# A change to a kernel

A Trainium2 kernel in Tile. Each change is traced through the code before it is run; then its result is given, and at the end why.

## The inputs

From the reference program:

~~~python
kernel_name = 'mk_seq_preln_d1_jaxref_r4_29c9e0'
_drawn_inputs = setup_inputs
def setup_inputs(seed: int=0):
    np.random.seed(seed)
    _w = jnp.asarray
    def _L0_attn_setup():
        import jax, jax.numpy as jnp
        import numpy as np
        NUM_HEADS = 16
        def _l2_normalize_complex(z):
            n = jnp.sqrt(jnp.sum(jnp.abs(z) ** 2, axis=-1, keepdims=True))
            return z / n
        key = jax.random.key(seed)
        k1, k2, k3, k4 = jax.random.split(key, 4)
        B, S, D = (4, 1024, 512)
        scale = 1.0 / np.sqrt(D)
        return {'x': jax.random.normal(k1, (B, S, D), dtype=jnp.float32), 'W_q': jax.random.normal(k2, (D, D), dtype=jnp.float32) * scale, 'W_kv': jax.random.normal(k3, (D, D), dtype=jnp.float32) * scale, 'W_o': jax.random.normal(k4, (D, D), dtype=jnp.float32) * scale}
    _L0_attn_in = _L0_attn_setup()
    def _L0_ffn_setup():
        import jax, jax.numpy as jnp
        import numpy as np
        B, S, H, I = (1, 64, 512, 1536)
        def _quantized_matmul(x, w, scale):
            wq = w.astype(jnp.float8_e4m3fn).astype(x.dtype)
            y = jnp.einsum('bsi,io->bso', x, wq)
            return y * scale
        key = jax.random.key(seed)
        ks = jax.random.split(key, 7)
        return {'x': jax.random.normal(ks[0], (B, S, H), dtype=jnp.float32), 'gate_w': jax.random.normal(ks[1], (H, I), dtype=jnp.float32) * 0.02, 'up_w': jax.random.normal(ks[2], (H, I), dtype=jnp.float32) * 0.02, 'down_w': jax.random.normal(ks[3], (I, H), dtype=jnp.float32) * 0.02, 'gate_scale': jax.random.uniform(ks[4], (I,), dtype=jnp.float32, minval=0.5, maxval=1.5), 'up_scale': jax.random.uniform(ks[5], (I,), dtype=jnp.float32, minval=0.5, maxval=1.5), 'down_scale': jax.random.uniform(ks[6], (H,), dtype=jnp.float32, minval=0.5, maxval=1.5)}
    _L0_ffn_in = _L0_ffn_setup()
    _d = {'L0_attn_x': _L0_attn_in['x'], 'L0_attn_W_q': _L0_attn_in['W_q'], 'L0_attn_W_kv': _L0_attn_in['W_kv'], 'L0_attn_W_o': _L0_attn_in['W_o'], 'L0_ffn_gate_w': _L0_ffn_in['gate_w'], 'L0_ffn_up_w': _L0_ffn_in['up_w'], 'L0_ffn_down_w': _L0_ffn_in['down_w'], 'L0_ffn_gate_scale': _L0_ffn_in['gate_scale'], 'L0_ffn_up_scale': _L0_ffn_in['up_scale'], 'L0_ffn_down_scale': _L0_ffn_in['down_scale']}
    _x0 = _d['L0_attn_x']
    _d['L0_attn_x'] = jax.random.normal(jax.random.fold_in(jax.random.key(seed), 1), (4, 512, 512), dtype=_x0.dtype)
    del _x0
    return _d
def setup_inputs(seed=0):
    import zlib
    import numpy as np
    out = dict(_drawn_inputs(seed))
    spreads = {}
    factors = {}
    for name, (base, spread) in spreads.items():
        noise = np.random.default_rng([zlib.crc32(name.encode()), seed]).standard_normal(out[name].shape)
        drawn = base * np.exp(spread * noise) if base else spread * noise
        out[name] = jnp.asarray(drawn.astype(out[name].dtype))
    for name, factor in factors.items():
        out[name] = (out[name] * factor).astype(out[name].dtype)
    return out
~~~

## The kernel

This version passes the check below.

~~~python
from contextlib import ExitStack
import concourse.bass as bass
import concourse.tile as tile
from concourse import mybir
from concourse._compat import with_exitstack
F32 = mybir.dt.float32
I32 = mybir.dt.int32
F32R = mybir.dt.float32r
AF = mybir.ActivationFunctionType
ALU = mybir.AluOpType
AX = mybir.AxisListType
PSUM = bass.MemoryType.PSUM
P = 128
HD = 32
HK = HD // 2
EPS = 1e-5
E4M3_MIN_NORMAL = 2.0**-6
E4M3_OVERFLOW = 464.0
ROUNDER = 1.5 * 2.0**20
DOWN = 2.0**-40
HUGE = 3.0e38
@with_exitstack
def tile_fft_attention_then_fp8_ffn(
    ctx: ExitStack,
    tc: tile.TileContext,
    x: bass.AP,
    w_q: bass.AP,
    w_kv: bass.AP,
    w_oT: bass.AP,
    gate_w: bass.AP,
    up_w: bass.AP,
    down_w: bass.AP,
    gate_scale: bass.AP,
    up_scale: bass.AP,
    down_scale: bass.AP,
    tables: bass.AP,
    out: bass.AP,
):
    nc = tc.nc
    B, S, D = x.shape
    FF = gate_w.shape[1]
    H = D // HD
    KC = D // P
    MC = FF // P
    TC = S // P
    NB = FF // S
    ctx.enter_context(tc.manual_schedule())
    const = ctx.enter_context(tc.tile_pool(name="const", bufs=1))
    big = ctx.enter_context(tc.tile_pool(name="big", bufs=6))
    work = ctx.enter_context(tc.tile_pool(name="work", bufs=2))
    ps = ctx.enter_context(tc.tile_pool(name="ps", bufs=2, space=PSUM))
    dram = ctx.enter_context(tc.tile_pool(name="dram", bufs=1, space=bass.MemoryType.DRAM))
    chunks = [(b, c) for b in range(B) for c in range(TC)]
    N = len(chunks)
    tab = const.tile([P, 5, P], F32, name="tab")
    nc.sync.dma_start(tab, tables)
    fwd, inv, tri, ones, ident = (tab[:, i, :] for i in range(5))
    xt = {}
    def load_x(i):
        b, c = chunks[i]
        t = work.tile([P, D], F32, tag="x", name=f"x_{b}_{c}", bufs=6)
        nc.sync.dma_start(t, x[b, c * P : (c + 1) * P, :])
        xt[i] = t
    def big_tile(name, dtype=F32):
        return big.tile([P, KC, D], dtype, tag="big", name=name)
    load_x(0)
    raw = []
    for i, w in enumerate((w_q, w_kv, w_oT)):
        t = big_tile(f"raw{i}")
        nc.sync.dma_start(t, w.rearrange("(k p) n -> p k n", p=P))
        raw.append(t)
        if i < 2:
            load_x(i + 1)
    gus = const.tile([P, 2, MC], F32, name="gus")
    dsc = const.tile([P, D], F32, name="dsc")
    nc.scalar.dma_start(gus[:, 0, :], gate_scale)
    nc.scalar.dma_start(gus[:, 1, :], up_scale)
    nc.scalar.dma_start(dsc, down_scale.partition_broadcast(P))
    nhalf = const.tile([P, 2 * H], F32, name="nhalf")
    nc.gpsimd.memset(nhalf, -0.5)
    tri_r = const.tile([P, P], F32R, name="tri_r")
    ones_r = const.tile([P, P], F32R, name="ones_r")
    nc.vector.tensor_copy(tri_r, tri)
    nc.vector.tensor_copy(ones_r, ones)
    wg = const.tile([P, KC, FF], F32R, name="wg")
    wu = const.tile([P, KC, FF], F32R, name="wu")
    wd = const.tile([P, MC, D], F32R, name="wd")
    y_all = dram.tile([B, TC, P, D], F32, name="y_all")
    wq = big_tile("wq")
    wkv = big_tile("wkv")
    wo = big_tile("wo")
    def fold_in(w, r):
        for i in range(KC):
            pw = ps.tile([P, D], F32, tag="acc", name="pw", bufs=4)
            for j in range(KC):
                nc.tensor.matmul(
                    pw[:, j * P : (j + 1) * P],
                    lhsT=r[:, j, i * P : (i + 1) * P],
                    rhs=fwd,
                    start=True,
                    stop=True,
                )
            nc.scalar.copy(w[:, i, :], pw)
    def fold_out(w, r):
        for j in range(KC):
            pw = ps.tile([P, D], F32, tag="acc", name="pw", bufs=4)
            nc.tensor.matmul(pw, lhsT=inv, rhs=r[:, j, :], start=True, stop=True)
            nc.scalar.copy(w[:, j, :], pw)
    QN = 1024
    QH = QN // D
    units = []
    for n in range(NB):
        for dst, src in ((wg, gate_w), (wu, up_w), (wd, down_w)):
            for k in range(0, KC, QH):
                if src is down_w:
                    to = dst[:, n * KC + k : n * KC + k + QH, :]
                else:
                    to = dst[:, k : k + QH, n * D : (n + 1) * D]
                units.append((to, src, n, k))
    staged = {}
    quant = {}
    def load_unit(u):
        _, src, n, k = units[u]
        if k == 0:
            t = big_tile("rawf")
            if src is down_w:
                rows = src[n * KC * P : (n + 1) * KC * P, :]
            else:
                rows = src[:, n * D : (n + 1) * D]
            nc.sync.dma_start(t, rows.rearrange("(k p) n -> p k n", p=P))
            staged[u] = staged[u + 1] = t
    def quant_abs(u):
        if u >= len(units):
            return
        k = units[u][3]
        w = staged[u][:, k : k + QH, :]
        a = work.tile([P, QH, D], F32, tag="qa", name=f"qa_{u}")
        nc.scalar.activation(a, w, AF.Abs, scale=DOWN)
        quant[u] = (w, a)
    def quant_step(u):
        if u not in quant:
            return
        w, a = quant[u]
        m = work.tile([P, QH, D], F32, tag="qm", name=f"qm_{u}", bufs=1)
        nc.vector.tensor_scalar(
            m.bitcast(I32), a.bitcast(I32), 0x7F800000, None, ALU.bitwise_and
        )
        nc.gpsimd.tensor_scalar(a, a, -E4M3_OVERFLOW * DOWN, HUGE, ALU.add, ALU.mult)
        quant[u] = (w, a, m)
    def quant_floor(u):
        if u in quant:
            _, a, m = quant[u]
            nc.vector.scalar_tensor_tensor(m, a, E4M3_MIN_NORMAL * DOWN, m, ALU.max, ALU.max)
    def quant_round(u):
        if u in quant:
            w, a, m = quant.pop(u)
            nc.vector.scalar_tensor_tensor(a, m, ROUNDER / DOWN, w, ALU.mult, ALU.add)
            nc.vector.scalar_tensor_tensor(
                units[u][0], m, -ROUNDER / DOWN, a, ALU.mult, ALU.add
            )
    def stats(src, name):
        st = work.tile([P, 6], F32, tag="st6", name=f"st_{name}")
        nc.vector.bn_stats(st, src)
        mv = work.tile([P, 2], F32, tag="mv", name=f"mv_{name}", bufs=3)
        nc.vector.bn_aggr(mv, st)
        rstd = work.tile([P, 1], F32, tag="rstd", name=f"rstd_{name}", bufs=3)
        nc.gpsimd.tensor_scalar(rstd, mv[:, 1:2], EPS, None, ALU.add)
        nc.gpsimd.tensor_tensor(rstd, rstd, nhalf[:, 0:1], ALU.pow)
        return mv, rstd
    def normed(src, mv_rstd, name):
        mv, rstd = mv_rstd
        xn = work.tile([P, D], F32, tag="xn", name=f"xn_{name}")
        nc.vector.tensor_scalar(xn, src, mv[:, 0:1], rstd, ALU.subtract, ALU.mult)
        return xn
    def transpose(src, name):
        pt = ps.tile([P, KC, P], F32, tag="tp", name=f"pt_{name}")
        for k in range(KC):
            nc.tensor.transpose(pt[:, k, :], src[:, k * P : (k + 1) * P], ident)
        return pt
    def heads(t):
        return t.rearrange("p (h f) -> p h f", f=HD)
    st_x, xns, xnTs, pqs, sss, rns, qns, kns, sums, cums, qvs, qvTs, pos = (
        {} for _ in range(13)
    )
    def nm(i):
        return "%d_%d" % chunks[i]
    def x_stats(i):
        st_x[i] = stats(xt[i], f"a{nm(i)}")
    def x_norm(i):
        xns[i] = normed(xt[i], st_x.pop(i), f"a{nm(i)}")
    def x_transpose(i):
        pt = transpose(xns.pop(i), f"a{nm(i)}")
        xnTs[i] = work.tile([P, KC, P], F32, tag="T", name=f"xnT_{nm(i)}", bufs=3)
        nc.scalar.copy(xnTs[i], pt)
    def spectrum(i, j):
        if j == 0:
            pqs[i] = []
            sss[i] = work.tile([P, 2, H], F32, tag="ss", name=f"ss_{nm(i)}")
        pq = ps.tile([P, D], F32, tag="acc", name=f"pq{j}_{nm(i)}", bufs=4)
        w = (wq, wkv)[j]
        for k in range(KC):
            nc.tensor.matmul(
                pq, lhsT=xnTs[i][:, k, :], rhs=w[:, k, :], start=k == 0, stop=k == KC - 1
            )
        pqs[i].append(pq)
    def squares(i, j):
        sq = work.tile([P, D], F32, tag="tmp", name=f"sq{j}_{nm(i)}", bufs=3)
        nc.scalar.activation(sq, pqs[i][j], AF.Square)
        nc.vector.tensor_reduce(sss[i][:, j, :], heads(sq), AX.X, ALU.add)
    def norms(i):
        rns[i] = work.tile([P, 2, H], F32, tag="rn", name=f"rn_{nm(i)}")
        nc.gpsimd.tensor_tensor(
            rns[i].rearrange("p a h -> p (a h)"),
            sss.pop(i).rearrange("p a h -> p (a h)"),
            nhalf,
            ALU.pow,
        )
    def scaled(i, j, t):
        nc.vector.tensor_tensor(
            heads(t),
            heads(pqs[i][j]),
            rns[i][:, j, :].unsqueeze(2).to_broadcast([P, H, HD]),
            ALU.mult,
        )
    def k_scaled(i):
        kn = work.tile([P, D], F32, tag="kn", name=f"kn_{nm(i)}", bufs=3)
        scaled(i, 1, kn)
        kh = work.tile([P, D], F32R, tag="kh", name=f"kh_{nm(i)}", bufs=3)
        kl = work.tile([P, D], F32R, tag="kl", name=f"kl_{nm(i)}", bufs=3)
        nc.scalar.copy(kh, kn)
        kns[i] = (kn, kh, kl)
    def k_low(i):
        kn, kh, kl = kns[i]
        nc.vector.tensor_tensor(kl, kn, kh.bitcast(F32), ALU.subtract)
    def q_scaled(i):
        qns[i] = work.tile([P, D], F32, tag="qn", name=f"qn_{nm(i)}")
        scaled(i, 0, qns[i])
    def k_sum(i):
        c = chunks[i][1]
        if c == 0:
            sums[i + 1] = kns[i]
        elif c + 1 < TC:
            s = work.tile([P, D], F32, tag="ksum", name=f"ksum_{nm(i)}")
            nc.gpsimd.tensor_tensor(s, sums[i][0], kns[i][0], ALU.add)
            sh = work.tile([P, D], F32R, tag="sh", name=f"sh_{nm(i)}")
            sl = work.tile([P, D], F32R, tag="sl", name=f"sl_{nm(i)}")
            nc.scalar.copy(sh, s)
            sums[i + 1] = (s, sh, sl)
    def k_sum_low(i):
        if 0 < chunks[i][1] < TC - 1:
            s, sh, sl = sums[i + 1]
            nc.vector.tensor_tensor(sl, s, sh.bitcast(F32), ALU.subtract)
    def running(i):
        cum = ps.tile([P, D], F32, tag="b", name=f"cum_{nm(i)}")
        parts = [(tri_r, v) for v in kns[i][1:]]
        if chunks[i][1] > 0:
            parts = [(ones_r, v) for v in sums[i][1:]] + parts
        for n, (w, v) in enumerate(parts):
            nc.tensor.matmul(cum, lhsT=w, rhs=v, start=n == 0, stop=n == len(parts) - 1)
        cums[i] = cum
    def products(i):
        qn, cum = qns.pop(i), cums.pop(i)
        qv = work.tile([P, D], F32, tag="qv", name=f"qv_{nm(i)}")
        cross = work.tile([P, D], F32, tag="tmp", name=f"cross_{nm(i)}", bufs=3)
        qh, ch, vh, xh = heads(qn), heads(cum), heads(qv), heads(cross)
        nc.vector.tensor_tensor(qv, qn, cum, ALU.mult)
        nc.vector.tensor_tensor(xh[:, :, :HK], qh[:, :, :HK], ch[:, :, HK:], ALU.mult)
        nc.vector.tensor_tensor(xh[:, :, HK:], qh[:, :, HK:], ch[:, :, :HK], ALU.mult)
        nc.gpsimd.tensor_tensor(
            vh[:, :, 1:HK], vh[:, :, 1:HK], vh[:, :, HK + 1 :], ALU.subtract
        )
        nc.gpsimd.tensor_tensor(
            vh[:, :, HK + 1 :], xh[:, :, 1:HK], xh[:, :, HK + 1 :], ALU.add
        )
        qvs[i] = qv
    def v_transpose(i):
        pt = transpose(qvs.pop(i), f"v{nm(i)}")
        qvTs[i] = work.tile([P, KC, P], F32, tag="T", name=f"qvT_{nm(i)}", bufs=3)
        nc.scalar.copy(qvTs[i], pt)
    def project(i):
        po = ps.tile([P, D], F32, tag="b", name=f"po_{nm(i)}")
        qvT = qvTs.pop(i)
        for k in range(KC):
            nc.tensor.matmul(
                po, lhsT=qvT[:, k, :], rhs=wo[:, k, :], start=k == 0, stop=k == KC - 1
            )
        pos[i] = po
    def finish(i):
        b, c = chunks[i]
        y = xt.pop(i)
        nc.vector.tensor_tensor(y, pos.pop(i), y, ALU.add)
        nc.sync.dma_start(y_all[b, c], y)
    ys, yhs, yls, st_y = {}, {}, {}, {}
    def load_y(b):
        ys[b] = big_tile(f"ys_{b}")
        nc.sync.dma_start(ys[b], y_all[b].rearrange("c p d -> p c d"))
    def y_stats(b, c):
        st_y[b, c] = stats(ys[b][:, c, :], f"f{b}_{c}")
    def y_norm(b, c):
        if c == 0:
            yhs[b] = big_tile(f"yh_{b}", F32R)
            yls[b] = big_tile(f"yl_{b}", F32R)
        xns["y", b, c] = normed(ys[b][:, c, :], st_y.pop((b, c)), f"f{b}_{c}")
    def y_transpose(b, c):
        pt = transpose(xns.pop(("y", b, c)), f"f{b}_{c}")
        s = slice(c * P, (c + 1) * P)
        hi, lo = yhs[b][:, :, s], yls[b][:, :, s]
        nc.scalar.copy(hi, pt)
        nc.vector.tensor_tensor(lo, pt, hi.bitcast(F32), ALU.subtract)
    def ffn(b, between):
        yh, yl = yhs.pop(b), yls.pop(b)
        y = ys.pop(b)
        fused = {}
        pd = []
        for m in range(MC + 1):
            if m < MC:
                pgu = []
                for j, w in enumerate((wg, wu)):
                    p = ps.tile([P, S], F32, tag="b", name=f"gu{j}_{b}_{m}")
                    for k in range(KC):
                        for v in (yh, yl):
                            nc.tensor.matmul(
                                p,
                                lhsT=w[:, k, m * P : (m + 1) * P],
                                rhs=v[:, k, :],
                                start=k == 0 and v is yh,
                                stop=k == KC - 1 and v is yl,
                            )
                    pgu.append(p)
                g = work.tile([P, S], F32, tag="tmp", name=f"g_{b}_{m}", bufs=3)
                nc.scalar.activation(g, pgu[0], AF.Silu, scale=gus[:, 0, m : m + 1])
                f = work.tile([P, S], F32, tag="qn", name=f"f_{b}_{m}")
                nc.vector.scalar_tensor_tensor(
                    f, pgu[1], gus[:, 1, m : m + 1], g, ALU.mult, ALU.mult
                )
                fh = work.tile([P, S], F32R, tag="kh", name=f"fh_{b}_{m}", bufs=3)
                fl = work.tile([P, S], F32R, tag="kl", name=f"fl_{b}_{m}", bufs=3)
                nc.scalar.copy(fh, f)
                between(m, 0)
                nc.vector.tensor_tensor(fl, f, fh.bitcast(F32), ALU.subtract)
                fused[m] = (fh, fl)
            if m > 0:
                for c in range(TC):
                    if m == 1:
                        pd.append(ps.tile([P, D], F32, tag="acc", name=f"pd_{b}_{c}", bufs=4))
                    for v in fused[m - 1]:
                        nc.tensor.matmul(
                            pd[c],
                            lhsT=v[:, c * P : (c + 1) * P],
                            rhs=wd[:, m - 1, :],
                            start=m == 1 and v is fused[m - 1][0],
                            stop=m == MC and v is fused[m - 1][1],
                        )
            between(m, 1)
        for c in range(TC):
            o = work.tile([P, D], F32, tag="qv", name=f"o_{b}_{c}")
            nc.vector.tensor_tensor(o, pd[c], dsc, ALU.mult)
            nc.gpsimd.tensor_tensor(o, o, y[:, c, :], ALU.add)
            nc.sync.dma_start(out[b, c * P : (c + 1) * P, :], o)
    U1 = 12
    def at(f, i, *more):
        if 0 <= i < N:
            f(i, *more)
    for i in range(2):
        x_stats(i)
        x_norm(i)
    x_transpose(0)
    fold_in(wq, raw[0])
    fold_in(wkv, raw[1])
    for i in range(N + 3):
        u = i - 1
        at(spectrum, i, 0)
        if i == 0:
            fold_out(wo, raw[2])
        if i < U1:
            load_unit(i)
        at(x_stats, i + 2)
        if i == N - 3:
            load_y(0)
        yc = i - (N - 2)
        if 0 <= yc < TC:
            y_stats(0, yc)
        at(finish, i - 3)
        at(load_x, i + 3)
        at(k_scaled, i - 1)
        at(k_sum, i - 1)
        at(q_scaled, i - 1)
        at(k_low, i - 1)
        if u < U1:
            quant_step(u)
        at(squares, i, 0)
        at(spectrum, i, 1)
        at(k_sum_low, i - 1)
        if u < U1:
            quant_floor(u)
        at(squares, i, 1)
        at(norms, i)
        at(v_transpose, i - 2)
        at(x_norm, i + 2)
        if 0 <= yc < TC:
            y_norm(0, yc)
        at(running, i - 1)
        at(products, i - 1)
        at(project, i - 2)
        at(x_transpose, i + 1)
        if 0 <= yc < TC:
            y_transpose(0, yc)
        if u < U1:
            quant_round(u)
        if u + 1 < U1:
            quant_abs(u + 1)
    for b in range(B):
        def between(m, part, b=b):
            if b == 0:
                u = U1 + m
                if part == 0 and u < len(units):
                    if m == 0:
                        load_unit(u)
                        quant_abs(u)
                    quant_step(u)
                    quant_floor(u)
                elif part == 1 and u < len(units):
                    if u + 1 < len(units):
                        load_unit(u + 1)
                        quant_abs(u + 1)
                    quant_round(u)
            if b + 1 < B:
                c = m - (MC - TC)
                if m == MC - TC - 2 and part == 0:
                    load_y(b + 1)
                if 0 <= c < TC:
                    if part == 0:
                        y_stats(b + 1, c)
                    else:
                        y_norm(b + 1, c)
                        y_transpose(b + 1, c)
        ffn(b, between)
def _tables():
    import numpy as np
    n = np.arange(HD)[:, None]
    k = np.arange(1, HK)[None, :]
    a = 2.0 * np.pi * ((n * k) % HD) / HD
    one, alt = np.ones((HD, 1)), 1.0 - 2.0 * (n % 2)
    rt = 1.0 / np.sqrt(HD)
    fwd = np.concatenate([one * rt, np.cos(a) / 4, alt * rt, np.sin(a) / 4], axis=1)
    inv = np.concatenate([one, np.cos(a), alt, np.sin(a)], axis=1) / HD
    t = np.zeros((P, 5, P), np.float32)
    t[:, 0] = np.kron(np.eye(P // HD), fwd)
    t[:, 1] = np.kron(np.eye(P // HD), inv)
    t[:, 2] = np.triu(np.ones((P, P)))
    t[:, 3] = 1.0
    t[:, 4] = np.eye(P)
    return t
def kernel(**inputs):
    import numpy as np
    import concourse.bacc as bacc
    from concourse.bass_utils import run_bass_kernel_spmd
    def chunked(v):
        return np.ascontiguousarray(np.asarray(v).reshape(-1, P).T)
    given = {k: np.asarray(v) for k, v in inputs.items()}
    sent = {
        "x": given["L0_attn_x"],
        "w_q": given["L0_attn_W_q"],
        "w_kv": given["L0_attn_W_kv"],
        "w_oT": given["L0_attn_W_o"].T,
        "gate_w": given["L0_ffn_gate_w"],
        "up_w": given["L0_ffn_up_w"],
        "down_w": given["L0_ffn_down_w"],
        "gate_scale": chunked(given["L0_ffn_gate_scale"]),
        "up_scale": chunked(given["L0_ffn_up_scale"]),
        "down_scale": given["L0_ffn_down_scale"],
        "tables": _tables(),
    }
    nc = bacc.Bacc("TRN2", target_bir_lowering=False, num_devices=1)
    arrays, args = {}, []
    for name, a in sent.items():
        a = np.ascontiguousarray(a)
        arrays[f"in_{name}"] = a
        args.append(
            nc.dram_tensor(f"in_{name}", a.shape, mybir.dt.from_np(a.dtype), kind="ExternalInput").ap()
        )
    args.append(nc.dram_tensor("out_0", given["L0_attn_x"].shape, F32, kind="ExternalOutput").ap())
    with tile.TileContext(nc) as tc:
        tile_fft_attention_then_fp8_ffn(tc, *args)
    r = run_bass_kernel_spmd(nc, [arrays], core_ids=[0])
    return r.results[0]["out_0"]
~~~

## The check

Each version is built for the chip and then run in the instruction-level simulator with its race detector on. The run must end, and the outputs must be finite and agree with the reference within bounds. A version can fail by a data race, a semaphore race, a deadlock, NaN or inf, wrong values, a read of memory that it has not written, or a refusal by the build. The simulator fills memory that was never written with NaN and refuses most reads of bytes that still belong to an earlier tile. Tile gives a tile its slot at its first write; tiles of one tag take their slots in the order in which the code first writes them, while other ready work may be reordered; a deadlock over slots is found when the kernel is built.

## Change 1, to the kernel above

~~~diff
--- before.py
+++ after.py
@@ -159,17 +159,17 @@
                 units[u][0], m, -ROUNDER / DOWN, a, ALU.mult, ALU.add
             )
     def stats(src, name):
-        st = work.tile([P, 6], F32, tag="st6", name=f"st_{name}")
+        st = work.tile([P, 6], F32, tag="st6", name=f"st_{name}", bufs=3)
         nc.vector.bn_stats(st, src)
-        mv = work.tile([P, 2], F32, tag="mv", name=f"mv_{name}", bufs=3)
+        mv = work.tile([P, 2], F32, tag="mv", name=f"mv_{name}", bufs=5)
         nc.vector.bn_aggr(mv, st)
-        rstd = work.tile([P, 1], F32, tag="rstd", name=f"rstd_{name}", bufs=3)
+        rstd = work.tile([P, 1], F32, tag="rstd", name=f"rstd_{name}", bufs=5)
         nc.gpsimd.tensor_scalar(rstd, mv[:, 1:2], EPS, None, ALU.add)
         nc.gpsimd.tensor_tensor(rstd, rstd, nhalf[:, 0:1], ALU.pow)
         return mv, rstd
     def normed(src, mv_rstd, name):
         mv, rstd = mv_rstd
-        xn = work.tile([P, D], F32, tag="xn", name=f"xn_{name}")
+        xn = work.tile([P, D], F32, tag="xn", name=f"xn_{name}", bufs=3)
         nc.vector.tensor_scalar(xn, src, mv[:, 0:1], rstd, ALU.subtract, ALU.mult)
         return xn
     def transpose(src, name):
@@ -307,7 +307,7 @@
         hi, lo = yhs[b][:, :, s], yls[b][:, :, s]
         nc.scalar.copy(hi, pt)
         nc.vector.tensor_tensor(lo, pt, hi.bitcast(F32), ALU.subtract)
-    def ffn(b, between):
+    def ffn(b, on_pe, behind):
         yh, yl = yhs.pop(b), yls.pop(b)
         y = ys.pop(b)
         fused = {}
@@ -336,9 +336,9 @@
                 fh = work.tile([P, S], F32R, tag="kh", name=f"fh_{b}_{m}", bufs=3)
                 fl = work.tile([P, S], F32R, tag="kl", name=f"fl_{b}_{m}", bufs=3)
                 nc.scalar.copy(fh, f)
-                between(m, 0)
                 nc.vector.tensor_tensor(fl, f, fh.bitcast(F32), ALU.subtract)
                 fused[m] = (fh, fl)
+                on_pe(m)
             if m > 0:
                 for c in range(TC):
                     if m == 1:
@@ -351,9 +351,10 @@
                             start=m == 1 and v is fused[m - 1][0],
                             stop=m == MC and v is fused[m - 1][1],
                         )
-            between(m, 1)
+            if m < MC:
+                behind(m)
         for c in range(TC):
-            o = work.tile([P, D], F32, tag="qv", name=f"o_{b}_{c}")
+            o = work.tile([P, D], F32, tag="x", name=f"o_{b}_{c}", bufs=6)
             nc.vector.tensor_tensor(o, pd[c], dsc, ALU.mult)
             nc.gpsimd.tensor_tensor(o, o, y[:, c, :], ALU.add)
             nc.sync.dma_start(out[b, c * P : (c + 1) * P, :], o)
@@ -367,19 +368,18 @@
     x_transpose(0)
     fold_in(wq, raw[0])
     fold_in(wkv, raw[1])
-    for i in range(N + 3):
+    Y0 = N - TC
+    for i in range(N):
         u = i - 1
+        yc = 2 * (i - Y0)
         at(spectrum, i, 0)
         if i == 0:
             fold_out(wo, raw[2])
         if i < U1:
             load_unit(i)
         at(x_stats, i + 2)
-        if i == N - 3:
+        if i == Y0 - 2:
             load_y(0)
-        yc = i - (N - 2)
-        if 0 <= yc < TC:
-            y_stats(0, yc)
         at(finish, i - 3)
         at(load_x, i + 3)
         at(k_scaled, i - 1)
@@ -394,47 +394,62 @@
         if u < U1:
             quant_floor(u)
         at(squares, i, 1)
+        for c in range(max(yc, 0), min(yc + 2, TC)):
+            y_stats(0, c)
         at(norms, i)
         at(v_transpose, i - 2)
         at(x_norm, i + 2)
-        if 0 <= yc < TC:
-            y_norm(0, yc)
         at(running, i - 1)
         at(products, i - 1)
         at(project, i - 2)
         at(x_transpose, i + 1)
-        if 0 <= yc < TC:
-            y_transpose(0, yc)
+        for c in range(max(yc - 2, 0), min(yc, TC)):
+            y_norm(0, c)
         if u < U1:
             quant_round(u)
         if u + 1 < U1:
             quant_abs(u + 1)
+        for c in range(max(yc - 4, 0), min(yc - 2, TC)):
+            y_transpose(0, c)
+    for u in range(U1, len(units)):
+        load_unit(u)
+    at(finish, N - 3)
+    k_scaled(N - 1)
+    q_scaled(N - 1)
+    k_low(N - 1)
     for b in range(B):
-        def between(m, part, b=b):
+        def on_pe(m, b=b):
+            if b == 0 and m == 0:
+                v_transpose(N - 2)
+                running(N - 1)
+                products(N - 1)
+                project(N - 2)
+            if b == 0 and m == 1:
+                finish(N - 2)
+                v_transpose(N - 1)
+            c = m - 8
+            if b + 1 < B and 0 <= c < TC:
+                y_transpose(b + 1, c)
+        def behind(m, b=b):
             if b == 0:
-                u = U1 + m
-                if part == 0 and u < len(units):
-                    if m == 0:
-                        load_unit(u)
-                        quant_abs(u)
+                if m == 1:
+                    project(N - 1)
+                    finish(N - 1)
+                u = U1 + m - 1
+                if u - 1 >= U1:
+                    quant_floor(u - 1)
+                    quant_round(u - 1)
+                if U1 <= u < len(units):
+                    quant_abs(u)
                     quant_step(u)
-                    quant_floor(u)
-                elif part == 1 and u < len(units):
-                    if u + 1 < len(units):
-                        load_unit(u + 1)
-                        quant_abs(u + 1)
-                    quant_round(u)
             if b + 1 < B:
-                c = m - (MC - TC)
-                if m == MC - TC - 2 and part == 0:
+                if m == 4:
                     load_y(b + 1)
-                if 0 <= c < TC:
-                    if part == 0:
-                        y_stats(b + 1, c)
-                    else:
-                        y_norm(b + 1, c)
-                        y_transpose(b + 1, c)
-        ffn(b, between)
+                if 0 <= m - 7 < TC:
+                    y_norm(b + 1, m - 7)
+                if 0 <= m - 6 < TC:
+                    y_stats(b + 1, m - 6)
+        ffn(b, on_pe, behind)
 def _tables():
     import numpy as np
     n = np.arange(HD)[:, None]
~~~

### Trace

1. Hunks in order.
- `stats`/`normed`: tag st6 goes from 2 to 3 slots, mv and rstd from 3 to 5, xn from 2 to 3.
- `ffn`: `between` becomes `on_pe(m)` (after `fl`) and `behind(m)` (after the down matmuls). `o` moves from tag "qv" to tag "x" (6 slots).
- Main loop: `range(N + 3)` becomes `range(N)`. `load_y(0)` moves to i=10, and the y work of batch 0 goes in pairs.
- After the loop: loads of units 12, 14 and 16, then `finish(13)`, `k_scaled(15)`, `q_scaled(15)`, `k_low(15)`.
- `on_pe`/`behind`: the attention tail, the last quantization units and the next batch's y work run inside `ffn`.

2. Constants: B=4, S=D=512, KC=TC=4, N=16, MC=12, NB=3, 18 units, U1=12, Y0=12.

3. Is there SBUF space?
- const: 2560 + 96 + 2048 + 128 + 512 + 512 + 3·24576 = 79584.
- big: 6·8192 = 49152.
- work: x 12288, qa 8192, qm 4096, the small stats tiles (3+5+5)·32 = 416, xn 6144, T 6144, ss and rn 512, tmp/kn/kh/kl 24576, qn/ksum/sh/sl/qv 20480. The sum is 82848.
- Total 211584 bytes. The Trainium skill's SBUF page gives 224 less 16 KiB, which is about 208 KiB. It fits with about 1,200 bytes to spare.

4. Does the tail cover every chunk? The loop ends at i=15 with `finish(12)`, `running(14)`, `project(13)` and `norms(15)`. `finish(13)` and the three calls for chunk 15 follow. `k_sum(15)` would do nothing, since c=3 fails `c + 1 < TC`. `on_pe(0)` does `v_transpose(14)`, `running(15)`, `products(15)`, `project(14)`. `on_pe(1)` does `finish(14)`, `v_transpose(15)`, and `behind(1)` does `project(15)`, `finish(15)`. `sums[15]` comes from `k_sum(14)` at i=15, with its low part from `k_sum_low(14)`. No name is read before it is made.

5. Batch 0's y work: stats of c=0,1 at i=12 and 2,3 at i=13; norms at 13 and 14; transposes at 14 and 15. The first load at i=10 follows the stores of `finish(0..3)` at i=3..6. mv peaks at i=13 with y0, y1, x15, y2, y3: five, as allotted.
   xn at i=14: y0, y1 and y2 are live when `y_norm(0, 3)` wants a fourth slot. Its release comes from PE transposes of y0, coded later. Do those need Vector work behind `y_norm(0, 3)`? They need only xn y0 and a "tp" bank, which ScalarE empties. Vector waits for PE, and PE can go on.

6. The big tag. At the end of the loop wo, ys_0, yh_0 and yl_0 are live. Units 12 and 14 take the slots of wq and wkv. Unit 16 must wait for wo, read last by `project(15)`, or for unit 13's rounding. Does that path need a DMA queued on SP behind unit 16? `project(15)` needs qvT_15 and a "b" bank, fed by Vector, PE, Pool and ScalarE only. That wait adds no cycle of its own. ys_1 at m=4 finds a slot (unit 13 was rounded at m=3). yh_1 and yl_1 at m=8 find two after unit 17 is rounded at m=7.

7. Quantization order: `behind(m)` starts unit 11+m and rounds unit 10+m, so unit 17 is rounded at m=7. The columns of units 12 to 15 are read from m=8 on, and wd blocks 8..11 from m=9 on. `quant_floor` and `quant_round` skip missing units by `if u in quant`.

8. The next batch: stats at m=6..9, norms at 7..10, transposes at 8..11, after the load at m=4. `yhs[b + 1]` exists from m=7, before its use at m=8.

9. The "b" PSUM tag, two banks, in first-write order: cum_14, po_13, gu0_0_0, gu1_0_0, cum_15, po_14, gu0_0_1, gu1_0_1, po_15.
- gu0_0_0 takes cum_14's bank, freed by `products(14)`. gu1_0_0 takes po_13's, freed by `finish(13)` after the loop.
- cum_15 and po_14 take the banks after Silu and the `f` product of m=0.
- gu0_0_1 takes cum_15's bank after `products(15)`.
- gu1_0_1 can take only po_14's bank. Its sole reader is `nc.vector.tensor_tensor(y, pos.pop(i), y, ALU.add)` in `finish(14)`.

10. Where is that add in Vector's order? In trip m=1 the code writes gu0 and gu1, then on Vector `f, pgu[1], gus[:, 1, m : m + 1], g`, then `fl`, and only then `on_pe(1)` with `finish(14)`. So the `f` product reads gu1_0_1, whose matmuls need po_14's bank, and the add that frees that bank stands behind `f` on Vector. Kept in code order, the ring is: gu1_0_1 waits for `finish(14)`; `finish(14)` is queued behind `f`; `f` waits for gu1_0_1. The Trainium skill's PSUM page calls the VectorE queue strict FIFO, so the engine cannot step over `f`.

11. Can the builder lift the add over `f`? It is ready once `project(14)` is done, and ready work may be reordered in general. The kernel, however, enters `tc.manual_schedule()`, whose body is not printed. The code interleaves steps by hand for each engine (`quant_step` and `quant_floor` kept apart around Pool work), which fits a kept order. Step 5 and step 6 survive a kept per-engine order; this place does not. po_15 is harmless: `finish(15)` follows `project(15)` inside `behind(1)`, before the m=2 tiles.

12. Other tags in the tail. kh/kl: fh_0_0 takes a slot whose reader `running(13)` or `running(14)` is past. qn: f_0_0 takes qn_14's, freed by `products(14)`. acc: the four pd tiles follow `k_scaled(15)` and `q_scaled(15)`. x: the `o` tiles come after `finish(10..15)`. Operands are legal: Pool still touches only SBUF.

13. Weighing. Data flow, indices, space and values hold. The one ring is over the two "b" banks at m=1 of the first `ffn`: certain if each engine's order is the code's, absent if the builder lifts `finish(14)`. The hand-ordered schedule makes the ring the likelier outcome, found as a slot deadlock at build. A pass is the main alternative.

Verdict before the run: it deadlocks (chance of passing: 42 in 100).

### Result

The version passed the check. It also gave the right result on a Trainium2 chip.

## Why change 1 passed

A near version deadlocked:

~~~text
DeadlockException: Deadlock detected!
Tile mv_f0_2_1251 (needed by I-1252, InstBNStatsAggregate from kernel.py::165) is waiting for a slot of tag 'mv' of pool 'work' (bufs=3); all of that tag's slots are held by mv_a3_3_1223, mv_f0_0_1166, mv_f0_1_1173.
If the tiles on a line above must be live at the same time, raise bufs= for their tag or give some of them another tag.
  line 498, in kernel: with tile.TileContext(nc) as tc:
~~~

From that version to this one:

~~~diff
--- before.py
+++ after.py
@@ -160,9 +160,9 @@
             )
     def stats(src, name):
-        st = work.tile([P, 6], F32, tag="st6", name=f"st_{name}")
+        st = work.tile([P, 6], F32, tag="st6", name=f"st_{name}", bufs=3)
         nc.vector.bn_stats(st, src)
-        mv = work.tile([P, 2], F32, tag="mv", name=f"mv_{name}", bufs=3)
+        mv = work.tile([P, 2], F32, tag="mv", name=f"mv_{name}", bufs=5)
         nc.vector.bn_aggr(mv, st)
-        rstd = work.tile([P, 1], F32, tag="rstd", name=f"rstd_{name}", bufs=3)
+        rstd = work.tile([P, 1], F32, tag="rstd", name=f"rstd_{name}", bufs=5)
         nc.gpsimd.tensor_scalar(rstd, mv[:, 1:2], EPS, None, ALU.add)
         nc.gpsimd.tensor_tensor(rstd, rstd, nhalf[:, 0:1], ALU.pow)
@@ -170,5 +170,5 @@
     def normed(src, mv_rstd, name):
         mv, rstd = mv_rstd
-        xn = work.tile([P, D], F32, tag="xn", name=f"xn_{name}")
+        xn = work.tile([P, D], F32, tag="xn", name=f"xn_{name}", bufs=3)
         nc.vector.tensor_scalar(xn, src, mv[:, 0:1], rstd, ALU.subtract, ALU.mult)
         return xn
~~~

The tightest place is `y_stats` for batch 0. At i=13 the code writes `x_stats(15)`, then `y_stats(0, 2)` and `y_stats(0, 3)`; the readers `x_norm(15)`, `y_norm(0, 0)` and `y_norm(0, 1)` come later. So mv_a3_3, mv_f0_0 to mv_f0_3 are live together: five, and as many rstd. `bufs=5` on both tags holds them exactly.

The near version has three. Its message lists mv_a3_3, mv_f0_0 and mv_f0_1 as holders while mv_f0_2 waits at `nc.vector.bn_aggr(mv, st)`. The Vector instructions that free them stand behind that one. The message names only mv. With mv at five and rstd still at three, Pool would wait at the rstd of y2, but Vector needs nothing from Pool behind that wait to reach `x_norm(15)` and `y_norm(0, 0)`, which free the slots; so by the printed code rstd alone would not close a ring (not run).

The third `xn` slot also carries weight: at i=13 xn of chunk 15, y0 and y1 are live, and chunk 15 is transposed only at i=14. Two slots were not run with mv cured.

The two "b" banks of `ffn` also hold. gu0_0_1 has one reader, the Silu on ScalarE, so its bank is free for gu1_0_1 without `finish(14)`. The deciding rule, that a tile takes any free slot of its tag, is Tile's allocation; the message's "all of that tag's slots are held by" agrees. The result includes a correct run on the chip.

The trace in hindsight. Step 9 went wrong: "gu1_0_1 can take only po_14's bank." It assumed that gu0_0_1 keeps its bank until gu1_0_1 is written. The printed code shows otherwise: `nc.scalar.activation(g, pgu[0], AF.Silu, scale=gus[:, 0, m : m + 1])` is its only reader, and it needs nothing from gu1_0_1. After it that bank is free. At worst PE stalls for the Silu, so the ring of step 10 does not exist, even with each engine in code order, and step 11's question whether the builder lifts `finish(14)` decides nothing. The near version's message fits a Vector order that was not rearranged to escape.

Step 13's certain-or-absent weighing falls with it. The ring blamed is not in the passing version.

Step 5 counted the five mv correctly, and it closed the risk that the near version hit. It passed over xn at i=13, where chunk 15, y0 and y1 fill three slots.

The byte totals in step 3 recount correctly.

To carry over. When tiles of one tag seem to form a ring, list every slot's last reader, the newest tile's included, since a tile read early by another engine can give its slot to the next. When statistics are moved ahead of the normalizations that read them, count those live at the peak against `bufs`.
